# A change to a kernel

A Trainium2 kernel in raw Bass. Each change is traced through the code before it is run; then its result is given, and at the end why.

## The kernel

This version passes the check below. Parts that the changes do not touch are left out, as marked.

~~~python
import concourse.bass as bass
from concourse import mybir
from contextlib import ExitStack
P = 128
F = 128
VIEWS = 4
ROW = 132
TPU = 5
WIN = 56
SPAN = 112
LEAD = 8
CHUNK = 250
SPLITS = TPU
LATE = 3
EARLY = 2 * TPU - LATE
# ... lines 16 to 30 left out
FULL = (P, P)
# ... lines 32 to 35 left out
def rounds(eng, n, body, last=None, full=FULL, unroll=1):
    extra = () if last is None else (full,)
    if n > 1:
        body(0, *extra)
    steps = max(n - 2, 0) // unroll
    if steps:
        with eng.Fori(0, steps) as i:
            for j in range(unroll):
                body(unroll * i + (j + 1), *extra)
    for r in range(1 + steps * unroll, n - 1):
        body(r, *extra)
    body(n - 1, *(() if last is None else (last,)))
# ... lines 48 to 73 left out
def resnorm_gnn(nc, x, src, dst, edge_weight, W_ft, b_ft, W_conv, b_conv, velocity_factor,
                velocity_params, attention, bn_scale, bn_bias, W1, b1, ln_scale, ln_bias, W2, b2,
                L1_W, L1_b, out):
    N, E = x.shape[0], src.shape[0]
# ... lines 78 to 86 left out
    assert N % CHUNK == 0 and N // CHUNK % 2 == 0 and N <= 2 ** 15 and NU <= 512
# ... lines 88 to 110 left out
    aggT_flat = nc.dram_tensor("aggT", [NG * F * AT_PART], FP32).ap()
    aggT = aggT_flat[0:F * VIEWS * N].rearrange("(f v n) -> f v n", f=F, v=VIEWS)
    gathered4 = nc.dram_tensor("gathered4", [NG, P, EARLY * ROW], FP32).ap()
# ... lines 114 to 119 left out
    with top:
        def tensor(ctx, name, shape, dt=FP32):
            return ctx.enter_context(nc.sbuf_tensor(name, shape, dt))
# ... lines 123 to 230 left out
        with ExitStack() as ctx:
# ... lines 232 to 275 left out
            def _(sp):
# ... lines 277 to 280 left out
                def load(q):
# ... lines 282 to 287 left out
                quads(sp, load)
# ... lines 289 to 591 left out
        with nc.If(is_sorted()):
            with ExitStack() as ctx:
                SPT = 2 * TPU
                zeros = tensor(ctx, "w_zeros", [P, ZERO_PART])
                at_src = [tensor(ctx, f"w_at_src{h}", [P, EARLY], I32) for h in range(2)]
                src_row = [tensor(ctx, f"w_src_row{h}", [P, EARLY, ROW]) for h in range(2)]
# ... lines 598 to 642 left out
                pr = bank(ctx, "w_pr", [P, 1024])
                pg = [bank(ctx, f"w_pg{a}", [P, NT, 3]) for a in range(LATE)]
                pd = bank(ctx, "w_pd", [P, 2, TPU, 9])
                pf = bank(ctx, "w_pf", [P, SPT, NB])
                rec = bank(ctx, "w_rec", [P, 2, CELL])
                (zeros_ready, aggT_zeroed, sorted_zeroed, consts_made, consts_ready, index_ready,
                 slots_ready, late_staged, grid_split, win_split, split_step, spread, seen, pick_ready,
                 picked, grid_picked, masked_ready, measured, measure_step, hot_ready, hot_cast,
                 prefixed, ranked_ready, rank_step, vals_ready, recorded, taken, cell_ready,
                 run_ready, end_step, place_found) = (
                    sem(ctx, f"w_{n}") for n in (
                        "zeros_ready", "aggT_zeroed", "sorted_zeroed", "consts_made", "consts_ready",
                        "index_ready", "slots_ready", "late_staged", "grid_split", "win_split",
                        "split_step", "spread", "seen", "pick_ready", "picked", "grid_picked",
                        "masked_ready", "measured", "measure_step", "hot_ready", "hot_cast", "prefixed",
                        "ranked_ready", "rank_step", "vals_ready", "recorded", "taken",
                        "cell_ready", "run_ready", "end_step", "place_found"))
                window_in = [sem(ctx, f"w_window_in{h}") for h in range(2)]
                rows_in = [sem(ctx, f"w_rows_in{h}") for h in range(2)]
                rows_out = [sem(ctx, f"w_rows_out{h}") for h in range(2)]
                scattered = sem(ctx, "w_scattered")
                block = ctx.enter_context(nc.Block())
                def outside(q):
                    return isinstance(q.c, int) and not 0 <= q.c < NG
                def turn(q):
                    return q.c // 2 if isinstance(q.c, int) else (q.c - q.h) // 2
                def chunks(eng, body):
                    for c in range(4):
                        body(Quad(c, c % 2))
                    end = (NG - 1) // 2 * 2
                    with eng.Fori(2, end // 2) as m:
                        for h in range(2):
                            body(Quad(2 * m + h, h))
                    for c in range(end, NG + 2):
                        body(Quad(c, c % 2))
                def tiles(q):
                    return bass.ds(q.c * SPT, SPT)
                def early_tiles(q):
                    return bass.ds(q.c * SPT, EARLY)
                def late_tiles(q):
                    return bass.ds(q.c * SPT + EARLY, LATE)
                @block.sync
                def _(sp):
                    def load(q):
                        if outside(q):
                            return
                        after(sp, win_split, q.c - 1)
                        for a in range(2):
                            base = sp.value_load(unit_base[0:1, bass.ds(2 * q.c + a, 1)], min_val=0,
                                                 max_val=N - WIN)
                            sp.dma_start(pos_win[q.h][:, a, :], node_table[bass.ds(base, WIN), F:ROW])\
                                .then_inc(window_in[q.h], 16)
                    def store(q):
                        if outside(q):
                            return
                        sp.wait_ge(rows_in[q.h], 16 * EARLY * (turn(q) + 1))
                        sp.dma_start(gathered4[bass.ds(q.c, 1), :, :].rearrange("a p m -> (a p) m"),
                                     src_row[q.h][:, :, :].rearrange("p k f -> p (k f)"))\
                            .then_inc(rows_out[q.h], 16)
                    sp.wait_ge(zeros_ready, 1)
                    for z in range(ZERO_PARTS):
                        sp.dma_start(by_partition(sorted_table)[:, z * ZERO_PART:(z + 1) * ZERO_PART],
                                     zeros[:, :]).then_inc(sorted_zeroed, 16)
                    def body(q):
                        load(q)
                        store(q.back(1))
                    chunks(sp, body)
                    for h in range(2):
                        sp.wait_ge(rows_out[h], 16 * ((NG + 1 - h) // 2))
                    sp.wait_ge(aggT_zeroed, 16 * NG)
                @block.gpsimd
                def _(pool):
                    nc.gpsimd.iota(tile_start_i[:, :, :], [[P, NT], [0, 3]], base=0,
                                   channel_multiplier=0).then_inc(consts_made, 1)
                    nc.gpsimd.iota(hi_iota_i[:, :], [[BUCKET, NB]], base=0, channel_multiplier=0)\
                        .then_inc(consts_made, 1)
                    nc.gpsimd.iota(starts_i[:, :], [[P, BLOCKED]], base=DENSE, channel_multiplier=REGION)\
                        .then_inc(consts_made, 1)
                    nc.gpsimd.memset(before_f[:, :], 1.0).then_inc(consts_made, 1)
                    pool.wait_ge(consts_made, 4)
                    nc.gpsimd.affine_select(out=before_f[:, :], in_=before_f[:, :], compare_op=ALU.is_gt,
                                            fill=0.0, base=0, pattern=[[1, P]],
                                            channel_multiplier=-1).then_inc(consts_made, 1)
                    def gather(q):
                        if outside(q):
                            return
                        gate(pool, index_ready, q.c + 1, pool_passed)
                        gate(pool, rows_out[q.h], 16 * turn(q), pool_passed)
                        gate(pool, measured, q.c - 1, pool_passed)
                        for k in range(EARLY):
                            pool.indirect_dma_start(
                                src_row[q.h][:, k, :], None, node_table,
                                bass.IndirectOffsetOnAxis(ap=at_src[q.h][:, k:k + 1], axis=0),
                            ).then_inc(rows_in[q.h], 16)
                    def scatter(q):
                        if outside(q):
                            return
                        if isinstance(q.c, int) and q.c == 0:
                            pool.wait_ge(sorted_zeroed, 16 * ZERO_PARTS)
                        gate(pool, cell_ready, q.c + 1, pool_passed)
                        gate(pool, scattered, 16 * q.c, pool_passed)
                        pool.indirect_dma_start(
                            sorted_table, bass.IndirectOffsetOnAxis(ap=at_cell[q.h][:, 0:1], axis=0),
                            rec_sb[q.h][:, :, :].rearrange("p c w -> p (c w)"), None)\
                            .then_inc(scattered, 16)
                    def body(q):
                        gather(q)
                        scatter(q.back(2))
                    chunks(pool, body)
                    pool.wait_ge(scattered, 16 * NG)
                @block.scalar
                def _(act):
                    def stage_index(q):
                        if outside(q):
                            return
                        after(act, rows_in[q.h], 16 * EARLY * turn(q))
                        nc.scalar.copy(at_src[q.h][:, :], src_i[:, early_tiles(q)])\
                            .then_inc(index_ready, 1)
                    def stage_slots(q):
                        if outside(q):
                            return
                        after(act, spread, 3 * q.c - 1)
                        nc.scalar.copy(slots[:, :], slot_b[:, tiles(q)]).then_inc(slots_ready, 1)
                    def stage_late(q):
                        if outside(q):
                            return
                        after(act, spread, 3 * q.c)
                        after(act, masked_ready, q.c - 1)
                        nc.scalar.copy(late_lo[:, :], src_lo[:, late_tiles(q)])
                        nc.scalar.copy(late_hi[q.h][:, :], src_hi[:, late_tiles(q)])\
                            .then_inc(late_staged, 1)
                    def find(q, n, to, rows_, width, free, free_at):
                        at = 3 * q.c + n
                        act.wait_ge(spread, at + 1)
                        after(act, pick_ready, at)
                        nc.scalar.activation(apart[0:rows_, 0:width], pr[0:rows_, 0:width], ACT.Abs,
                                             bias=neg_p[0:rows_, 0:1]).then_inc(seen, 1)
                        act.wait_ge(seen, at + 1)
                        after(act, free, free_at)
                        nc.scalar.activation(to[:, :], apart[0:rows_, 0:width], ACT.Relu,
                                             bias=one_c[0:rows_, 0:1], scale=-1.0).then_inc(pick_ready, 1)
                    def cast_hot(q):
                        if outside(q):
                            return
                        act.wait_ge(hot_ready, q.c + 1)
                        after(act, recorded, q.c - 1)
                        nc.scalar.copy(hot_f[q.h][:, :, :], hot[q.h][:, :, :]).then_inc(hot_cast, 1)
                    def take(q):
                        if outside(q):
                            return
                        act.wait_ge(recorded, q.c + 1)
                        after(act, scattered, 16 * (q.c - 1))
                        nc.scalar.copy(rec_sb[q.h][0:NB, :, :],
                                       rec[0:NB, :, :].rearrange("p w c -> p c w"))
                        after(act, run_ready, q.c - 1)
                        nc.scalar.activation(rec_sign[:, :], rec[0:NB, 0, :], ACT.Sign,
                                             accum_out=in_cell[q.h][0:NB, 0:1]).then_inc(taken, 1)
                    def zero(q):
                        if outside(q):
                            return
                        act.dma_start(aggT_flat[bass.ds(q.c * (P * AT_PART), P * AT_PART)]
                                      .rearrange("(p m) -> p m", p=P), zeros[:, 0:AT_PART])\
                            .then_inc(aggT_zeroed, 16)
                    def body(q):
                        stage_index(q.back(-1))
                        if not outside(q):
                            find(q, 0, pick[0], WIN, TPU * P, picked, q.c)
                            find(q, 1, pick[1], WIN, TPU * P, picked, q.c)
                        stage_slots(q.back(-1))
                        cast_hot(q)
                        if not outside(q):
                            find(q, 2, pick_lo, P, LATE * P, grid_picked, LATE * q.c)
                        stage_late(q.back(-1))
                        take(q.back(1))
                        zero(q)
                    stage_index(Quad(0, 0))
                    stage_slots(Quad(0, 0))
                    stage_late(Quad(0, 0))
                    act.wait_ge(zeros_ready, 1)
                    act.wait_ge(consts_ready, 1)
                    chunks(act, body)
                @block.tensor
                def _(pe):
                    def spread_slots(q, a):
                        pe.wait_ge(slots_ready, q.c + 1)
                        after(pe, seen, 3 * q.c + a)
                        for k in range(TPU):
                            last = nc.tensor.matmul(pr[0:WIN, k * P:(k + 1) * P],
                                                    slots[:, a * TPU + k:a * TPU + k + 1]
                                                    .to_broadcast([P, WIN]),
                                                    ident_b[:, :], start=True, stop=True)
# ... lines 834 to 902 left out
                def _(dve):
# ... lines 904 to 960 left out
                    def measure(q):
# ... lines 962 to 982 left out
                        dve.wait_ge(rows_in[q.h], 16 * EARLY * (turn(q) + 1))
                        nc.vector.tensor_tensor(dpos[:, 0:EARLY, :], src_row[q.h][:, :, F:F + 3],
                                                dst_pos[:, 0:EARLY, :], ALU.subtract)
                        chain.link(nc.vector.tensor_tensor(
                            dpos[:, EARLY:SPT, :], late_pos[:, :, :], dst_pos[:, EARLY:SPT, :],
# ... lines 988 to 1051 left out
        with nc.Else():
            with ExitStack() as ctx:
# ... lines 1054 to 1070 left out
                def _(sp):
# ... lines 1072 to 1084 left out
                    rounds(sp, NG, store)
# ... lines 1086 to 1089 left out
                def _(pool):
                    pool.wait_ge(pos_split, 16)
                    def gather(g):
                        for a in range(2):
                            u = 2 * g + a
                            gate(pool, index_ready, 2 * (u + 1), pool_passed)
                            gate(pool, rows_out[a], 16 * g, pool_passed)
                            gate(pool, measured, u - 1, pool_passed)
                            for k in range(TPU):
                                pool.indirect_dma_start(
                                    src_row[a][:, k, :], None, node_table,
                                    bass.IndirectOffsetOnAxis(ap=at_src[a][:, k:k + 1], axis=0),
                                ).then_inc(rows_in[a], 16)
                                pool.indirect_dma_start(
                                    dst_pos[a][:, k, :], None, pos_table,
                                    bass.IndirectOffsetOnAxis(ap=at_dst[a][:, k:k + 1], axis=0),
                                ).then_inc(rows_in[a], 16)
                    rounds(pool, NG, gather)
                @block.scalar
                def _(act):
# ... lines 1110 to 1117 left out
                    rounds(act, NG, indices)
                @block.vector
                def _(dve):
# ... lines 1121 to 1135 left out
                    rounds(dve, NG, measure)
# ... lines 1137 to 1237 left out
        with nc.If(is_sorted()):
            with ExitStack() as ctx:
# ... lines 1240 to 1266 left out
                def _(sp):
                    def store(g, h):
# ... lines 1269 to 1271 left out
                        sp.dma_start(aggT[:, :, bass.ds(base, SPAN)], total[h][:, :, 0:SPAN])\
                            .then_inc(stored, 16)
                    def load(i, spans):
                        for s in range(spans):
                            g = ALL * i + s
                            after(sp, unit_summed, 2 * (g - ALL + 1))
                            sp.dma_start(row_in[s][:, 0:EARLY, :].rearrange("p k f -> p (k f)"),
# ... lines 1279 to 1282 left out
                    rounds(sp, RR, load, RLAST, ALL)
# ... lines 1284 to 1287 left out
                def _(dve):
# ... lines 1289 to 1320 left out
                    rounds(dve, RR, weigh, RLAST, ALL)
# ... lines 1322 to 1324 left out
                def _(act):
                    def stage_late(g, i, s):
                        after(act, late_in[s], 16 * LATE * i)
                        nc.scalar.copy(at_late[s][:, :], src_i[:, bass.ds(g * (2 * TPU) + EARLY, LATE)])\
# ... lines 1329 to 1351 left out
                    rounds(act, RR - 1, weigh, ALL, ALL)
                    weigh(RR - 1, RLAST)
                @block.tensor
                def _(pe):
                    def sum_units(i, spans):
                        for g, s, u, b in units(i, spans):
# ... lines 1358 to 1362 left out
                            for k in range(TPU):
                                if b % 2 * TPU + k == EARLY:
# ... lines 1365 to 1369 left out
                    rounds(pe, RR, sum_units, RLAST, ALL)
                @block.gpsimd
                def _(pool):
                    def gather(g, i, s):
                        gate(pool, late_staged[s], i + 1, pool_passed)
                        gate(pool, unit_summed, 2 * (g - ALL + 1), pool_passed)
                        for a in range(LATE):
                            pool.indirect_dma_start(
                                row_in[s][:, EARLY + a, :], None, node_table,
                                bass.IndirectOffsetOnAxis(ap=at_late[s][:, a:a + 1], axis=0),
                            ).then_inc(late_in[s], 16)
                    def serve(i, spans):
                        for s in range(spans):
                            g = ALL * i + s
                            gather(g, i, s)
                    rounds(pool, RR, serve, RLAST, ALL)
        with nc.Else():
            with ExitStack() as ctx:
# ... lines 1388 to 1410 left out
                def _(sp):
                    def load(g):
# ... lines 1413 to 1418 left out
                    rounds(sp, NG, load)
                @block.scalar
                def _(act):
# ... lines 1422 to 1437 left out
                    rounds(act, NG, stage)
                @block.tensor
                def _(pe):
# ... lines 1441 to 1457 left out
                    rounds(pe, NG, unit)
                @block.vector
                def _(dve):
# ... lines 1461 to 1480 left out
                            chain.link(nc.vector.tensor_scalar(to_trash[:, :], node[a][:, :], -1.0,
                                                               trash[:, 0:1], ALU.mult, ALU.add))
                            chain.link(nc.vector.scalar_tensor_tensor(
                                out=moved[:, :], in0=before[a][:, :], scalar=0.5, in1=to_trash[:, :],
                                op0=ALU.is_gt, op1=ALU.mult))
                            chain.link(nc.vector.tensor_tensor(at_node[a][:, :], moved[:, :],
                                                               node[a][:, :], ALU.add))
                            dve.nop().then_inc(at_ready, 1)
                    rounds(dve, NG, unit)
                @block.gpsimd
                def _(pool):
                    def scatter(g):
                        for a in range(2):
                            u = 2 * g + a
                            gate(pool, at_ready, u + 1, pool_passed)
                            for k in range(TPU):
                                q, j = TPU * u + k, (TPU * a + k) % 2
                                pool.wait_ge(total_ready, q + 1)
                                gate(pool, added, 16 * q, pool_passed)
                                pool.indirect_dma_start(
                                    agg, bass.IndirectOffsetOnAxis(ap=at_node[a][:, k:k + 1], axis=0),
                                    total[j][:, :], None, compute_op=ALU.add).then_inc(added, 16)
                    rounds(pool, NG, scatter)
                    pool.wait_ge(added, 16 * TPU * NU)
            with ExitStack() as ctx:
                a_in = [tensor(ctx, f"t_in{s}", [P, VIEWS * F]) for s in range(2)]
                a_out = [tensor(ctx, f"t_out{s}", [P, VIEWS, P]) for s in range(2)]
                pa = [bank(ctx, f"t_pa{s}", [P, VIEWS, P]) for s in range(2)]
                a_loaded = [sem(ctx, f"t_loaded{s}") for s in range(2)]
                a_stored = [sem(ctx, f"t_stored{s}") for s in range(2)]
                a_transposed = sem(ctx, "t_transposed")
                a_copied = sem(ctx, "t_copied")
                block = ctx.enter_context(nc.Block())
                @block.sync
                def _(sp):
                    def load(i, r=FULL):
                        for s in range(2):
                            t = 2 * i + s
                            after(sp, a_transposed, t - 1)
                            sp.dma_start(a_in[s][0:r[s], :], rows(agg, t, r[s])).then_inc(a_loaded[s], 16)
                    rounds(sp, NT // 2, load, LAST)
                @block.tensor
                def _(pe):
                    def tile(i, r=FULL):
                        for s in range(2):
                            t = 2 * i + s
                            pe.wait_ge(a_loaded[s], 16 * (i + 1))
                            after(pe, a_copied, t - 1)
                            for v in range(VIEWS):
                                last = nc.tensor.transpose(pa[s][:, v, 0:r[s]],
                                                           a_in[s][0:r[s], v * F:(v + 1) * F],
                                                           ident[0:r[s], 0:r[s]])
                            last.then_inc(a_transposed, 1)
                    rounds(pe, NT // 2, tile, LAST)
                @block.scalar
                def _(act):
                    def tile(i, r=FULL):
                        for s in range(2):
                            t = 2 * i + s
                            act.wait_ge(a_transposed, t + 1)
                            after(act, a_stored[s], 16 * i)
                            nc.scalar.copy(a_out[s][:, :, 0:r[s]], pa[s][:, :, 0:r[s]])\
                                .then_inc(a_copied, 1)
                    rounds(act, NT // 2, tile, LAST)
                @block.gpsimd
                def _(pool):
                    def store(i, r=FULL):
                        for s in range(2):
                            t = 2 * i + s
                            gate(pool, a_copied, t + 1, pool_passed)
                            pool.dma_start(aggT[:, :, bass.ds(t * P, r[s])], a_out[s][:, :, 0:r[s]])\
                                .then_inc(a_stored[s], 16)
                    rounds(pool, NT // 2, store, LAST)
                    for s in range(2):
                        pool.wait_ge(a_stored[s], 16 * (NT // 2))
        pre_rows = [tensor(top, f"pre_rows{j}", [P, NB, F + 1])[:, :, :] for j in range(EARLY_TILES - 1)]
        pre_rows.append(aberr_room[:, 0:NB * (F + 1)].rearrange("p (b f) -> p b f", b=NB))
        with ExitStack() as both:
            bn_scale_c = tensor(both, "bn_scale_c", [P, VIEWS])
            bn_bias_c = tensor(both, "bn_bias_c", [P, VIEWS])
            l1_wT = tensor(both, "l1_wT", [P, F])
            with ExitStack() as ctx:
                NC = N // CHUNK
                BS = 5 if NC % 5 == 0 else 2
                a_in = [tensor(ctx, f"a_in{s}", [P, VIEWS, CHUNK]) for s in range(BS)]
                stats = tensor(ctx, "stats", [P, VIEWS, NC * 6])
                moments = tensor(ctx, "moments", [P, VIEWS, 2])
                small = tensor(ctx, "small", [P, VIEWS])
                soft = tensor(ctx, "soft", [VIEWS, F])
                peak = tensor(ctx, "peak", [VIEWS, 1])
                mass = tensor(ctx, "mass", [VIEWS, 1])
                softT = tensor(ctx, "softT", [P, VIEWS])
                pw = bank(ctx, "pw", [P, P])
                px = bank(ctx, "px", [P, P])
                a_loaded = [sem(ctx, f"a_loaded{s}") for s in range(BS)]
                a_measured = sem(ctx, "a_measured")
                peak_ready = sem(ctx, "peak_ready")
                soft_ready = sem(ctx, "soft_ready")
                soft_scaled = sem(ctx, "soft_scaled")
                turned = sem(ctx, "turned")
                variance_ready = sem(ctx, "variance_ready")
                deviation_ready = sem(ctx, "deviation_ready")
                vector_step = sem(ctx, "vector_step4")
                block = ctx.enter_context(nc.Block())
                @block.sync
                def _(sp):
                    def load(i):
                        for s in range(BS):
                            c = BS * i + s
                            after(sp, a_measured, c - BS + 1)
                            sp.dma_start(a_in[s][:, :, :], aggT[:, :, bass.ds(c * CHUNK, CHUNK)])\
                                .then_inc(a_loaded[s], 16)
                    rounds(sp, NC // BS, load)
                @block.tensor
                def _(pe):
                    nc.tensor.transpose(pw[:, :], l1_w[:, :], ident[:, :]).then_inc(turned, 1)
                    pe.wait_ge(soft_scaled, 1)
                    nc.tensor.transpose(px[:, 0:VIEWS], soft[:, :], ident[0:VIEWS, 0:VIEWS])\
                        .then_inc(turned, 1)
                @block.scalar
                def _(act):
                    act.wait_ge(peak_ready, 1)
                    nc.scalar.activation(soft[:, :], att[:, :], ACT.Exp, bias=peak[:, 0:1],
                                         accum_out=mass[:, 0:1]).then_inc(soft_ready, 1)
                    act.wait_ge(variance_ready, 1)
                    nc.scalar.activation(small[:, :], small[:, :], ACT.Sqrt)\
                        .then_inc(deviation_ready, 1)
                @block.vector
                def _(dve):
                    def chunk(i):
                        for s in range(BS):
                            c = BS * i + s
                            dve.wait_ge(a_loaded[s], 16 * (i + 1))
                            for v in range(VIEWS):
                                last = nc.vector.bn_stats(stats[:, v, bass.ds(c * 6, 6)],
                                                          a_in[s][:, v, :])
                            last.then_inc(a_measured, 1)
                    rounds(dve, NC // BS, chunk)
                    chain = Chain(dve, vector_step)
                    chain.link(nc.vector.tensor_reduce(peak[:, :], att[:, :], axis=AX.X, op=ALU.max))
                    chain.link(nc.vector.tensor_scalar(peak[:, :], peak[:, :], -1.0, None, ALU.mult))
                    dve.nop().then_inc(peak_ready, 1)
                    dve.wait_ge(a_measured, NC)
                    for v in range(VIEWS):
                        chain.link(nc.vector.bn_aggr(moments[:, v, :], stats[:, v, :]))
                    chain.link(nc.vector.tensor_scalar(small[:, :], moments[:, :, 1], EPS, None,
                                                       ALU.add))
                    dve.nop().then_inc(variance_ready, 1)
                    dve.wait_ge(soft_ready, 1)
                    chain.link(nc.vector.reciprocal(mass[:, :], mass[:, :]))
                    chain.link(nc.vector.tensor_scalar(soft[:, :], soft[:, :], mass[:, 0:1], None,
                                                       ALU.mult))
                    dve.nop().then_inc(soft_scaled, 1)
                    dve.wait_ge(deviation_ready, 1)
                    chain.link(nc.vector.reciprocal(small[:, :], small[:, :]))
                    chain.link(nc.vector.tensor_tensor(bn_scale_c[:, :], small[:, :], bn_s[:, :],
                                                       ALU.mult))
                    chain.link(nc.vector.tensor_tensor(small[:, :], bn_scale_c[:, :],
                                                       moments[:, :, 0], ALU.mult))
                    chain.link(nc.vector.tensor_tensor(bn_bias_c[:, :], bn_b[:, :], small[:, :],
                                                       ALU.subtract))
                    dve.wait_ge(turned, 2)
                    chain.link(nc.vector.tensor_copy(l1_wT[:, :], pw[:, :]))
                    chain.link(nc.vector.tensor_copy(softT[:, :], px[:, 0:VIEWS]))
                    chain.link(nc.vector.tensor_tensor(bn_scale_c[:, :], bn_scale_c[:, :],
                                                       softT[:, :], ALU.mult))
                    chain.link(nc.vector.tensor_tensor(bn_bias_c[:, :], bn_bias_c[:, :],
                                                       softT[:, :], ALU.mult))
            with ExitStack() as ctx:
                a_in = [tensor(ctx, f"a_again{h}", [P, VIEWS, 4 * P]) for h in range(2)]
                view = [tensor(ctx, f"view{h}", [P, VIEWS, 4 * P]) for h in range(2)]
                x_in = [tensor(ctx, f"x_again{h}", [P, 4, F]) for h in range(2)]
                z_n = [tensor(ctx, f"z_n{h}", [P, 4, Z]) for h in range(2)]
                z_r = tensor(ctx, "z_r", [P, ZB, 4 * P])
                y = tensor(ctx, "y", [P, 4, F])
                x1 = [tensor(ctx, f"x1{h}", [P, 4, F]) for h in range(2)]
                x1T = tensor(ctx, "x1T", [P, 4 * P])
                h1 = [tensor(ctx, f"h1{h}", [P, 4, F]) for h in range(2)]
                zstat, zmom = tensor(ctx, "zstat", [P, 4, 6]), tensor(ctx, "zmom", [P, 4, 2])
                ystat, ymom = tensor(ctx, "ystat", [P, 4, 6]), tensor(ctx, "ymom", [P, 4, 2])
                zdev, ydev = tensor(ctx, "zdev", [P, 4]), tensor(ctx, "ydev", [P, 4])
                pz = [bank(ctx, f"pz{h}", [P, 4, Z]) for h in range(2)]
                pt = bank(ctx, "pt_z", [P, ZB, 4 * P])
                py = bank(ctx, "py", [P, 4, F])
                px = bank(ctx, "px1", [P, 4 * P])
                names = ("view_ready", "z_summed", "z_dev", "z_root", "z_ready", "z_turned", "z_relu",
                         "y_summed", "y_dev", "y_root", "x1_ready", "x1_turned", "x1T_ready",
                         "h1_summed", "h1_added", "h1_ready", "x_biased")
                (view_ready, z_summed, z_dev, z_root, z_ready, z_turned, z_relu, y_summed, y_dev,
                 y_root, x1_ready, x1_turned, x1T_ready, h1_summed, h1_added, h1_ready, x_biased) = (
                    sem(ctx, n) for n in names)
                loaded = [sem(ctx, f"loaded{h}") for h in range(2)]
                x_loaded = [sem(ctx, f"x_again_loaded{h}") for h in range(2)]
                x1_stored = [sem(ctx, f"x1_stored{h}") for h in range(2)]
                h1_stored = [sem(ctx, f"h1_stored{h}") for h in range(2)]
                low_stored = [sem(ctx, f"h1_low_stored{h}") for h in range(2)]
                pre_in = sem(ctx, "pre_in")
                z_step, y_step = sem(ctx, "z_step"), sem(ctx, "y_step")
                block = ctx.enter_context(nc.Block())
                @block.sync
                def _(sp):
                    def load(q):
                        if missing(q):
                            return
                        m = sum(sizes(q))
                        after(sp, view_ready, q.c - 1)
                        sp.dma_start(a_in[q.h][:, :, 0:m], aggT[:, :, bass.ds(q.c * (4 * P), m)])\
                            .then_inc(loaded[q.h], 16)
                        after(sp, y_dev, q.c - 1)
                        for t, k, n in stretches(q):
                            sp.dma_start(x_in[q.h][0:n, t:t + k, :], quad_rows(x, q, t, k, n))\
                                .then_inc(x_loaded[q.h], 16)
                    def store(table, held, ready, stored, q):
                        if missing(q):
                            return
                        sp.wait_ge(ready, q.c + 1)
                        for t, k, n in stretches(q):
                            sp.dma_start(quad_rows(table, q, t, k, n), held[q.h][0:n, t:t + k, :])\
                                .then_inc(stored[q.h], 16)
                    def store_low(q):
                        if isinstance(q.c, int) and 0 <= q.c < LOW_QUADS:
                            sp.dma_start(quad_rows(h1_low, q, 0, 4, P), h1[q.h][:, :, :])\
                                .then_inc(low_stored[q.h], 16)
                    def body(q):
                        load(q)
# ... lines 1706 to 1800 left out
                def _(act):
                    def make_view(q):
# ... lines 1803 to 1808 left out
                        for v in range(VIEWS):
                            last = nc.scalar.activation(view[q.h][:, v, 0:m], a_in[q.h][:, v, 0:m],
# ... lines 1811 to 1855 left out
                def _(dve):
                    STEPS = 4
                    def moments(chain, q, held, stat, mom, dev, dev_ready):
                        for t, n in enumerate(sizes(q)):
                            last = nc.vector.bn_stats(stat[0:n, t, :], held[0:n, t, :])
# ... lines 1861 to 1928 left out
        with nc.If(is_grouped()):
            with ExitStack() as ctx:
# ... lines 1931 to 2081 left out
                def _(pool):
# ... lines 2083 to 2086 left out
                    def gather(q):
                        if outside(q):
                            return
                        for r in range(PARTS):
                            gate(pool, unpacked, step(q, r) + 1, pool_passed)
                            gate(pool, dense_summed, step(q, r) - PARTS + 1, pool_passed)
                            for j in range(LIVE):
                                pool.indirect_dma_start(
                                    h_row[r][:, j, 0:F], None, h1_table,
                                    bass.IndirectOffsetOnAxis(ap=at_dst[r][:, j:j + 1], axis=0),
                                ).then_inc(rows_in[r][j // SUB], 16)
                    pool.wait_ge(ones_ready, PARTS)
                    buckets(pool, gather)
# ... lines 2100 to 2224 left out
                def _(dve):
# ... lines 2226 to 2304 left out
                    def sum_up(q):
# ... lines 2306 to 2327 left out
                        for t, n in halves:
                            last = nc.vector.bn_stats(ystat[0:n, t, :], y[q.h][0:n, t, :])
# ... lines 2330 to 2385 left out
        with nc.Else():
            with ExitStack() as ctx:
# ... lines 2388 to 2422 left out
                def _(act):
# ... lines 2424 to 2440 left out
                    rounds(act, NG, stage)
                @block.tensor
                def _(pe):
# ... lines 2444 to 2459 left out
                    rounds(pe, NG, unit)
                @block.vector
                def _(dve):
# ... lines 2463 to 2493 left out
                    rounds(dve, NG, unit)
                @block.gpsimd
                def _(pool):
                    pool.wait_ge(ones_ready, 2)
                    pool.wait_ge(sums_zeroed, 16 * len(clearing))
                    def gather(g, a):
                        u = 2 * g + a
                        gate(pool, index_ready, u + 1, pool_passed)
                        gate(pool, summed, TPU * (u - 1), pool_passed)
                        for k in range(TPU):
                            pool.indirect_dma_start(
                                h_row[a][:, k, 0:F], None, h1_table,
                                bass.IndirectOffsetOnAxis(ap=at_dst[a][:, k:k + 1], axis=0),
                            ).then_inc(rows_in[a], 16)
                    def scatter(g):
                        for a in range(2):
                            gather(g, a)
# ... lines 2511 to 2519 left out
                    rounds(pool, NG, scatter)
                    for k in range(TPU):
                        pool.wait_ge(added[k], 16 * NU)
            with ExitStack() as ctx:
# ... lines 2524 to 2539 left out
                def _(sp):
                    def load(q):
# ... lines 2542 to 2550 left out
                    quads(sp, load)
# ... lines 2552 to 2587 left out
                def _(dve):
                    STEPS = SPLITS - 2 + 6
                    def sum_up(q):
# ... lines 2591 to 2619 left out
                        for t, n in enumerate(sizes(q)):
                            last = nc.vector.bn_stats(ystat[0:n, t, :], y[q.h][0:n, t, :])
# ... lines 2622 to 2673 left out
~~~

## The check

Each version is built for the chip and then run in the instruction-level simulator with its race detector on. The run must end, and the outputs must be finite and agree with the reference within bounds. A version can fail by a data race, a semaphore race, a deadlock, NaN or inf, wrong values, a read of memory that it has not written, or a refusal by the build. The simulator fills memory that was never written with NaN and refuses most reads of bytes that still belong to an earlier tile. The race detector takes semaphore waits and drains, with what follows from them, as order. Queue order serves between TensorE's matmuls and transposes, except in the row-tile case below; on another engine it does not order a compute instruction's write after an earlier compute instruction's read, whatever the distance. It also counts as data races, when nothing orders them, two engines on one PSUM bank and 32-partition quadrant, reads included; two matmuls from different row tiles of one tiling mode into one bank and quadrant; and two Pool instructions in which different Q7 cores both read or both write the same 16 partitions, the cores being counted from each operand's start partition. A wait on an engine's compute instruction covers its earlier compute instructions. Most reads of SBUF or PSUM bytes last written under another tensor's name are refused, padding included.

## Change 1, to the kernel above

~~~diff
--- before.py
+++ after.py
@@ -1561,8 +1561,9 @@
             l1_wT = tensor(both, "l1_wT", [P, F])
             with ExitStack() as ctx:
                 NC = N // CHUNK
-                BS = 5 if NC % 5 == 0 else 2
-                a_in = [tensor(ctx, f"a_in{s}", [P, VIEWS, CHUNK]) for s in range(BS)]
+                PAIRS = NC // 2
+                BS = 5 if PAIRS % 5 == 0 else 1
+                a_in = [tensor(ctx, f"a_in{s}", [P, VIEWS, 2 * CHUNK]) for s in range(BS)]
                 stats = tensor(ctx, "stats", [P, VIEWS, NC * 6])
                 moments = tensor(ctx, "moments", [P, VIEWS, 2])
                 small = tensor(ctx, "small", [P, VIEWS])
@@ -1588,9 +1589,9 @@
                         for s in range(BS):
                             c = BS * i + s
                             after(sp, a_measured, c - BS + 1)
-                            sp.dma_start(a_in[s][:, :, :], aggT[:, :, bass.ds(c * CHUNK, CHUNK)])\
+                            sp.dma_start(a_in[s][:, :, :], aggT[:, :, bass.ds(c * (2 * CHUNK), 2 * CHUNK)])\
                                 .then_inc(a_loaded[s], 16)
-                    rounds(sp, NC // BS, load)
+                    rounds(sp, PAIRS // BS, load)
                 @block.tensor
                 def _(pe):
                     nc.tensor.transpose(pw[:, :], l1_w[:, :], ident[:, :]).then_inc(turned, 1)
@@ -1612,10 +1613,11 @@
                             c = BS * i + s
                             dve.wait_ge(a_loaded[s], 16 * (i + 1))
                             for v in range(VIEWS):
-                                last = nc.vector.bn_stats(stats[:, v, bass.ds(c * 6, 6)],
-                                                          a_in[s][:, v, :])
+                                for k in range(2):
+                                    last = nc.vector.bn_stats(stats[:, v, bass.ds(c * 12 + k * 6, 6)],
+                                                              a_in[s][:, v, k * CHUNK:(k + 1) * CHUNK])
                             last.then_inc(a_measured, 1)
-                    rounds(dve, NC // BS, chunk)
+                    rounds(dve, PAIRS // BS, chunk)
                     chain = Chain(dve, vector_step)
                     chain.link(nc.vector.tensor_reduce(peak[:, :], att[:, :], axis=AX.X, op=ALU.max))
                     chain.link(nc.vector.tensor_scalar(peak[:, :], peak[:, :], -1.0, None, ALU.mult))
~~~

### Trace

1. The diff by hunk.
 - Hunk 1: `PAIRS = NC // 2` is new. `BS` becomes 5 when `PAIRS % 5 == 0`, else 1. Each `a_in{s}` grows from [P, 4, 250] to [P, 4, 500] fp32. The number of `a_loaded{s}` semaphores follows `BS`.
 - Hunk 2: each sync load fetches 500 columns of `aggT` at `c * (2 * CHUNK)`. The trip count is `PAIRS // BS`.
 - Hunk 3: the vector `chunk` issues two `bn_stats` per view into `stats` at `c * 12 + k * 6`, reading `a_in[s][:, v, k * CHUNK:(k + 1) * CHUNK]`. It keeps one `last.then_inc(a_measured, 1)` per slot, and the trip count is `PAIRS // BS`.
 - Unchanged below it: `dve.wait_ge(a_measured, NC)`, `bn_aggr` over `stats[:, v, :]`, and the scalar and tensor blocks.

2. Do the trip counts cover every column? The assert `N % CHUNK == 0 and N // CHUNK % 2 == 0` makes NC even, so PAIRS = NC/2 exactly. With BS = 5 the division is exact by the condition, and with BS = 1 it is trivial. N is not printed, so take N = 10000 as an example: NC = 40, PAIRS = 20, BS = 5 and four rounds. `rounds(eng, 4, body)` runs body(0), a Fori of two steps giving i = 1 and 2, then body(3). Values of c run 0..4, 5..14 and 15..19. The column starts are 0, 500, ..., 9500, and the last load ends at 10000. The `aggT` view has exactly N columns, so there is no overrun and no gap.

3. Is the load legal in shape? The destination is [128, 4, 500] and the source is `aggT[:, :, bass.ds(c*500, 500)]`, also [128, 4, 500]. Both leave the partitions in dimension 0, and each run is 2000 contiguous bytes. The DMA goes from DRAM to SBUF on the sync queue with no cast. Nothing in the operands conflicts with the stated rules.

4. Does `stats` get fully written? For c = 0, k = 0 writes 0..5 and k = 1 writes 6..11. For c = 7 the ranges are 84..89 and 90..95. For c = 19 they are 228..233 and 234..239. The row holds NC * 6 = 240 values, so it is covered exactly once. Each `bn_stats` still sees 250 elements, the same statistic over the same columns as before. The count of groups given to `bn_aggr` stays at 40, with equal sizes. The values would be right if that code is reached.

5. Could a load overwrite a slot still being read? The load of pair c goes behind `after(sp, a_measured, c - BS + 1)`. For c = 5, slot 0, that asks for 1, the increment posted by pair 0. For c = 12 it asks for 8, posted by pair 7 in slot 2. For c = 19 it asks for 15, posted by pair 14 in slot 4. Pair c-5 posts the (c-4)th increment, which is the one wanted. The increment sits on the last `bn_stats` of its pair (v = 3, k = 1), and a wait on an engine instruction covers the earlier ones. The body of `after` is not printed, but this argument keeps its former meaning with the unit now being a pair.

6. Could the vector engine read a slot early? `dve.wait_ge(a_loaded[s], 16 * (i + 1))` expects one 16-increment per slot per round, and the load gives exactly one. In round i = 3 the wait is 64, after four loads. The next load of a slot is issued only after its previous measurement, so two loads are never in flight on one semaphore. The Trainium skill's page on DMA bandwidth and descriptors warns that two DMAs in flight sharing a semaphore can satisfy an intermediate count early; that does not arise here, since each slot has its own semaphore. The closing line is `a_loaded = [sem(ctx, f"a_loaded{s}") for s in range(BS)]`.

7. Is there space? With BS = 5, `a_in` goes from 5 * 4000 = 20000 to 5 * 8000 = 40000 bytes per partition. The total with the outer tensors cannot be formed, since many allocations are left out. The next scope, opened after this one closes under the same outer tensors, holds at least `a_in` 16384, `view` 16384, `x_in` 4096, `y` 2048, `x1` 4096, `x1T` 2048 and `h1` 4096, which is 49152 before `z_n` and `z_r`. The changed scope, at 40000 plus `stats` of 3840 plus about 600 for the small tensors, stays below that. The space question closes on that comparison.

8. What does the total of `a_measured` come to? The only line that increments it in this block is `last.then_inc(a_measured, 1)`. It is indented under `for s in range(BS)`, outside the loops over v and k. It fires once per value of c: five times per round, 20 times in all for the example, PAIRS in general. Before the change it fired once per 250-column chunk, NC = 40 times.

9. Who waits on that total? After the rounds, the vector block runs the two `peak` links, then `dve.nop().then_inc(peak_ready, 1)`, then `dve.wait_ge(a_measured, NC)`. This line is outside every hunk and `NC` is still `N // CHUNK`, so it asks for 40. The semaphore stands at 20 after pair 19. Can anything raise it further? The block's sync, tensor and scalar bodies are fully printed. Sync only waits on it, through `after`; tensor increments `turned`; scalar increments `soft_ready` and `deviation_ready`. No other increment exists, so the value stops at PAIRS = NC/2, below NC for any positive N.

10. What hangs with it? The vector engine never reaches `variance_ready` or `soft_scaled`. Scalar finishes its Exp through `peak_ready`, then stops at `act.wait_ge(variance_ready, 1)`. Tensor posts its first transpose, then stops at `pe.wait_ge(soft_scaled, 1)`. Sync has finished its 20 loads, its last wait needing only 15. Three engines are stuck and the block cannot end. No branch bypasses it, since this scope lies outside the sorted and grouped `nc.If` arms.

11. Could another failure arrive earlier? The loads and statistics before the wait are ordered by steps 5 and 6, and their operands match. `stats`, `a_in` and the small tensors have no early unwritten read, because `bn_aggr` sits behind the blocked wait.

12. Weighing: the column cover, the statistics layout, slot reuse and the space comparison hold. The final wait asks for twice the increments that the changed loop posts, and this is certain on every schedule. The forecast is a hang at `dve.wait_ge(a_measured, NC)`.

Verdict before the run: it deadlocks (chance of passing: 2 in 100).

### Result

The version deadlocked.

~~~text
DeadlockException: Deadlock detected!
simulate(): machine quiescent with 13 timeline(s) still parked — deadlock:
  The program has branches, so an instruction said to be still to come may never run.
  Core 0: DVE is stuck at I-7524 (BNStatsAggregate, kernel.py:1627): a_measured (Sem107) is 25 and must be >= 50. Everything found on this core that adds to it has run; DVE I-7517 (BNStats, kernel.py:1617) is the last in program order.
  Core 0: PL is stuck at I-7572 (EventSemaphore, just before kernel.py:127): barrier_Pool_Activation_PE_DVE_SP_gather (Sem96) is 1 and must be >= 4. ACT I-7563 (Drain, just after kernel.py:1607) would add 1, but comes 2 instruct
~~~

## Trying a fix

Steps 8 and 9 already found this fault. The message gives their wait its real numbers: `a_measured` is 25, one per pair, and `bn_aggr` still needs 50, so NC is 50 and PAIRS 25. The final wait must ask for PAIRS; that keeps the one increment per slot on which `after(sp, a_measured, c - BS + 1)` counts.

~~~diff
--- before.py
+++ after.py
@@ -1623,5 +1623,5 @@
                     chain.link(nc.vector.tensor_scalar(peak[:, :], peak[:, :], -1.0, None, ALU.mult))
                     dve.nop().then_inc(peak_ready, 1)
-                    dve.wait_ge(a_measured, NC)
+                    dve.wait_ge(a_measured, PAIRS)
                     for v in range(VIEWS):
                         chain.link(nc.vector.bn_aggr(moments[:, v, :], stats[:, v, :]))
~~~

The wait now asks for 25, which the last `bn_stats` of pair 24 posts, and that covers every earlier one before `bn_aggr` reads. PAIRS is 25, so BS stays 5 with five rounds, and columns and `stats` are covered exactly. The hang hid the later scopes, but they are unchanged. Space was settled by the build, which reached the simulator. Little risk remains beyond a wrong reading of `after`, whose body is not printed. Chance of passing: 96 in 100.

The patched version passed the check.

The run confirms that 25 increments meet the final wait and that nothing behind it in this kernel fails the check; the patched version was not run on a chip. The patch cures the fault: `bn_aggr` still waits for the last `bn_stats`, and no order is added. It gives up no overlap and no part of the change. The printed block shows no other wait to mend. The body of `after` remains unprinted.

## Why change 1 failed

The rule comes from the code and the message: a wait must not ask for more than all increments add up to. Before the change, one trip of the `s` loop in `chunk` covered one 250-column chunk and posted once, so the total was `NC` and the final wait matched it.

A chip would hang too (not run): no other engine increments `a_measured`, and the Trainium skill's page on debugging hangs lists unsatisfiable semaphore waits as a cause of kernel hangs.

The trace in hindsight. The forecast of a hang was right. Steps 8 and 9 decided it and hold. The 20 and 40 there belong to a declared example, N = 10000; the run's counts make N 12500. In step 10, "Three engines are stuck" undercounts: Pool is held at the barrier as well, so at least four are. Step 1 puts the scalar and tensor blocks below the third hunk; they stand above it, which changes nothing. Step 11 gives the blocked wait as the reason for all its tensors, but `a_in` and `peak` are read before it: the reads of `a_in` are ordered by `dve.wait_ge(a_loaded[s], 16 * (i + 1))`, those of `peak` by `chain.link` on the vector engine and by `peak_ready` for scalar's Exp. The slot arithmetic of step 5 recounts correctly, and so does the 49152 bytes of step 7; at `NC` = 50 `stats` takes 4800 bytes, which leaves the changed scope near 45400, still below. The first run settled that the build accepted the space and that the loop ran to its last `bn_stats`. The pass of the patched version bears out the values that step 4 expected. Step 5 leaned on the unprinted body of `after`, and the pass agrees with its reading.

To carry over. When a loop is regrouped so that one trip covers several old trips, recount the increments per trip and compare the total with every wait on that semaphore, also those outside the diff that still use the old count.
